# Software pipelining of the node-tile loops in `project` and `gates`: preparing the next pair of row tiles ahead of the current pair's logits

A Trainium2 kernel in raw Bass, reviewed for correctness before it was run.

## The reference

~~~python
import numpy as np
import jax
import jax.numpy as jnp
def _softmax(x, axis=-1):
    return jax.nn.softmax(x, axis=axis)
def _gelu(x):
    return jax.nn.gelu(x, approximate=True)
def _silu(x):
    return jax.nn.silu(x)
def _sigmoid(x):
    return jax.nn.sigmoid(x)
def _layernorm(x, axis=-1, eps=1e-05):
    m = jnp.mean(x, axis=axis, keepdims=True)
    v = jnp.var(x, axis=axis, keepdims=True)
    return (x - m) / jnp.sqrt(v + eps)
def _scatter_add(tgt, idx, src, axis=0):
    return tgt.at[idx].add(src)
def _segment_sum(src, seg, n):
    return jax.ops.segment_sum(src, seg, n)
kernel_name = 'mk_gnn_ffn_d2_gnn_r8_ecdbe1'
def setup_inputs(seed: int=0):
    np.random.seed(seed)
    _w = jnp.asarray
    def _rec_inputs():
        import jax
        import jax.numpy as jnp
        _gk = jax.random.key(seed)
        x = -0.0001126 + 1 * jax.random.normal(jax.random.fold_in(_gk, 1), (3750, 256), jnp.float32)
        src = jax.random.randint(jax.random.fold_in(_gk, 2), (60000,), 0, 3750, jnp.int32)
        dst = jax.random.randint(jax.random.fold_in(_gk, 3), (60000,), 0, 3750, jnp.int32)
        _o = jnp.argsort(dst, stable=True)
        src = src[_o]
        dst = dst[_o]
        edge_type_8 = jax.random.randint(jax.random.fold_in(_gk, 13), (60000,), 0, 8, jnp.int32)
        return (x, src, dst, edge_type_8)
    x, src, dst, edge_type_8 = _rec_inputs()
    def _L0_gnn_setup():
        import jax, jax.numpy as jnp
        import numpy as np
        N_NODES = 3750
        N_EDGES = 60000
        IN_FEAT = 256
        OUT_FEAT = 256
        N_RELS = 8
        N_HEADS = 4
        HEAD_DIM = OUT_FEAT // N_HEADS
        LEAKY_SLOPE = 0.2
        key = jax.random.key(seed)
        ks = jax.random.split(key, 8)
        inputs = jax.random.normal(ks[0], (N_NODES, IN_FEAT), dtype=jnp.float32)
        conv_weights = jax.random.normal(ks[1], (N_RELS, N_HEADS, IN_FEAT, HEAD_DIM), dtype=jnp.float32) * (1.0 / np.sqrt(IN_FEAT))
        attn_l = jax.random.normal(ks[2], (N_RELS, N_HEADS, HEAD_DIM), dtype=jnp.float32) * 0.1
        attn_r = jax.random.normal(ks[3], (N_RELS, N_HEADS, HEAD_DIM), dtype=jnp.float32) * 0.1
        h_bias = jax.random.normal(ks[4], (OUT_FEAT,), dtype=jnp.float32) * 0.02
        edge_src = jax.random.randint(ks[5], (N_EDGES,), 0, N_NODES, dtype=jnp.int32)
        edge_dst = jax.random.randint(ks[6], (N_EDGES,), 0, N_NODES, dtype=jnp.int32)
        edge_type = jax.random.randint(ks[7], (N_EDGES,), 0, N_RELS, dtype=jnp.int32)
        return {'inputs': inputs, 'conv_weights': conv_weights, 'attn_l': attn_l, 'attn_r': attn_r, 'h_bias': h_bias, 'edge_src': edge_src, 'edge_dst': edge_dst, 'edge_type': edge_type}
    _L0_gnn_all = _L0_gnn_setup()
    _L0_gnn_in = {k: v for k, v in _L0_gnn_all.items() if k in ('conv_weights', 'attn_l', 'attn_r', 'h_bias')}
    del _L0_gnn_all
    def _L0_ffn_setup():
        import jax, jax.numpy as jnp
        import numpy as np
        E = 8
        K = 2
        D = 256
        H = 512
        DOUT = 256
        EPS = 1e-05
        key = jax.random.key(seed)
        ks = jax.random.split(key, 9)
        s = 0.02
        return {'x': jax.random.normal(ks[0], (4, 1024, D), jnp.float32), 'gamma': 1.0 + 0.05 * jax.random.normal(ks[1], (D,), jnp.float32), 'beta': 0.05 * jax.random.normal(ks[2], (D,), jnp.float32), 'Wr': 0.01 * jax.random.normal(ks[3], (D, E), jnp.float32), 'br': jnp.zeros((E,), jnp.float32), 'W1': s * jax.random.normal(ks[4], (E, D, H), jnp.float32), 'b1': s * jax.random.normal(ks[5], (E, H), jnp.float32), 'W2': s * jax.random.normal(ks[6], (E, H, DOUT), jnp.float32), 'b2': s * jax.random.normal(ks[7], (E, DOUT), jnp.float32)}
    _L0_ffn_all = _L0_ffn_setup()
    _L0_ffn_in = {k: v for k, v in _L0_ffn_all.items() if k in ('gamma', 'beta', 'Wr', 'br', 'W1', 'b1', 'W2', 'b2')}
    del _L0_ffn_all
    def _L1_gnn_setup():
        import jax, jax.numpy as jnp
        import numpy as np
        N_ENT = 6250
        N_EDGE = 62500
        D = 256
        H1, C1 = (8, 64)
        NEG_SLOPE = 0.2
        LN_EPS = 1e-05
        def _gat_conv(x, edge_index, W, att_src, att_dst, bias, heads, out_ch, concat):
            n = x.shape[0]
            loops = jnp.arange(n)
            src = jnp.concatenate([edge_index[0], loops])
            dst = jnp.concatenate([edge_index[1], loops])
            h = (x @ W).reshape(n, heads, out_ch)
            a_src = jnp.sum(h * att_src[None], axis=-1)
            a_dst = jnp.sum(h * att_dst[None], axis=-1)
            e = jax.nn.leaky_relu(a_src[src] + a_dst[dst], NEG_SLOPE)
            m = jax.lax.stop_gradient(jax.ops.segment_max(e, dst, num_segments=n))
            p = jnp.exp(e - m[dst])
            denom = jax.ops.segment_sum(p, dst, num_segments=n)
            alpha = p / denom[dst]
            out = jax.ops.segment_sum(h[src] * alpha[..., None], dst, num_segments=n)
            out = out.reshape(n, heads * out_ch) if concat else out.mean(axis=1)
            return out + bias
        key = jax.random.key(seed)
        ks = jax.random.split(key, 12)
        s = 0.05
        return {'edge_index': jax.random.randint(ks[0], (2, N_EDGE), 0, N_ENT), 'x': jax.random.normal(ks[1], (N_ENT, D), dtype=jnp.float32), 'ln_w': jnp.ones((D,), jnp.float32), 'ln_b': jnp.zeros((D,), jnp.float32), 'W1': jax.random.normal(ks[2], (D, H1 * C1), dtype=jnp.float32) * s, 'att_src1': jax.random.normal(ks[3], (H1, C1), dtype=jnp.float32) * s, 'att_dst1': jax.random.normal(ks[4], (H1, C1), dtype=jnp.float32) * s, 'b1': jnp.zeros((H1 * C1,), jnp.float32), 'W2': jax.random.normal(ks[5], (H1 * C1, D), dtype=jnp.float32) * s, 'att_src2': jax.random.normal(ks[6], (1, D), dtype=jnp.float32) * s, 'att_dst2': jax.random.normal(ks[7], (1, D), dtype=jnp.float32) * s, 'b2': jnp.zeros((D,), jnp.float32)}
    _L1_gnn_all = _L1_gnn_setup()
    _L1_gnn_in = {k: v for k, v in _L1_gnn_all.items() if k in ('ln_w', 'ln_b', 'W1', 'att_src1', 'att_dst1', 'b1', 'W2', 'att_src2', 'att_dst2', 'b2')}
    del _L1_gnn_all
    def _L1_ffn_setup():
        import jax, jax.numpy as jnp
        import numpy as np
        BN_EPS = 0.001
        def _bn(h, g, b, m, v):
            return g * (h - m) * jax.lax.rsqrt(v + BN_EPS) + b
        key = jax.random.key(seed)
        ks = jax.random.split(key, 8)
        B, F, Df = (256, 64, 256)
        E, H, D = (8, 256, 256)
        s1 = 1.0 / np.sqrt(Df)
        s2 = 1.0 / np.sqrt(H)
        return {'x': jax.random.normal(ks[0], (B, F, Df), jnp.float32), 'Wr': jax.random.normal(ks[1], (Df, E), jnp.float32) * s1, 'br': jnp.zeros((E,), jnp.float32), 'W1': jax.random.normal(ks[2], (E, Df, H), jnp.float32) * s1, 'b1': jnp.zeros((E, H), jnp.float32), 'g1': jnp.ones((E, H), jnp.float32), 'be1': jnp.zeros((E, H), jnp.float32), 'm1': jnp.zeros((E, H), jnp.float32), 'v1': jnp.ones((E, H), jnp.float32), 'W2': jax.random.normal(ks[3], (E, H, H), jnp.float32) * s2, 'b2': jnp.zeros((E, H), jnp.float32), 'g2': jnp.ones((E, H), jnp.float32), 'be2': jnp.zeros((E, H), jnp.float32), 'm2': jnp.zeros((E, H), jnp.float32), 'v2': jnp.ones((E, H), jnp.float32), 'Wo': jax.random.normal(ks[4], (E, H, D), jnp.float32) * s2, 'bo': jnp.zeros((E, D), jnp.float32)}
    _L1_ffn_all = _L1_ffn_setup()
    _L1_ffn_in = {k: v for k, v in _L1_ffn_all.items() if k in ('Wr', 'br', 'W1', 'b1', 'g1', 'be1', 'm1', 'v1', 'W2', 'b2', 'g2', 'be2', 'm2', 'v2', 'Wo', 'bo')}
    del _L1_ffn_all
    return {'x': x, 'src': src, 'dst': dst, 'edge_type_8': edge_type_8, 'L0_gnn_conv_weights': _L0_gnn_in['conv_weights'], 'L0_gnn_attn_l': _L0_gnn_in['attn_l'], 'L0_gnn_attn_r': _L0_gnn_in['attn_r'], 'L0_gnn_h_bias': _L0_gnn_in['h_bias'], 'L0_ffn_gamma': _L0_ffn_in['gamma'], 'L0_ffn_beta': _L0_ffn_in['beta'], 'L0_ffn_Wr': _L0_ffn_in['Wr'], 'L0_ffn_br': _L0_ffn_in['br'], 'L0_ffn_W1': _L0_ffn_in['W1'], 'L0_ffn_b1': _L0_ffn_in['b1'], 'L0_ffn_W2': _L0_ffn_in['W2'], 'L0_ffn_b2': _L0_ffn_in['b2'], 'L1_gnn_ln_w': _L1_gnn_in['ln_w'], 'L1_gnn_ln_b': _L1_gnn_in['ln_b'], 'L1_gnn_W1': _L1_gnn_in['W1'], 'L1_gnn_att_src1': _L1_gnn_in['att_src1'], 'L1_gnn_att_dst1': _L1_gnn_in['att_dst1'], 'L1_gnn_b1': _L1_gnn_in['b1'], 'L1_gnn_W2': _L1_gnn_in['W2'], 'L1_gnn_att_src2': _L1_gnn_in['att_src2'], 'L1_gnn_att_dst2': _L1_gnn_in['att_dst2'], 'L1_gnn_b2': _L1_gnn_in['b2'], 'L1_ffn_Wr': _L1_ffn_in['Wr'], 'L1_ffn_br': _L1_ffn_in['br'], 'L1_ffn_W1': _L1_ffn_in['W1'], 'L1_ffn_b1': _L1_ffn_in['b1'], 'L1_ffn_g1': _L1_ffn_in['g1'], 'L1_ffn_be1': _L1_ffn_in['be1'], 'L1_ffn_m1': _L1_ffn_in['m1'], 'L1_ffn_v1': _L1_ffn_in['v1'], 'L1_ffn_W2': _L1_ffn_in['W2'], 'L1_ffn_b2': _L1_ffn_in['b2'], 'L1_ffn_g2': _L1_ffn_in['g2'], 'L1_ffn_be2': _L1_ffn_in['be2'], 'L1_ffn_m2': _L1_ffn_in['m2'], 'L1_ffn_v2': _L1_ffn_in['v2'], 'L1_ffn_Wo': _L1_ffn_in['Wo'], 'L1_ffn_bo': _L1_ffn_in['bo']}
def reference(x, src, dst, edge_type_8, L0_gnn_conv_weights, L0_gnn_attn_l, L0_gnn_attn_r, L0_gnn_h_bias, L0_ffn_gamma, L0_ffn_beta, L0_ffn_Wr, L0_ffn_br, L0_ffn_W1, L0_ffn_b1, L0_ffn_W2, L0_ffn_b2, L1_gnn_ln_w, L1_gnn_ln_b, L1_gnn_W1, L1_gnn_att_src1, L1_gnn_att_dst1, L1_gnn_b1, L1_gnn_W2, L1_gnn_att_src2, L1_gnn_att_dst2, L1_gnn_b2, L1_ffn_Wr, L1_ffn_br, L1_ffn_W1, L1_ffn_b1, L1_ffn_g1, L1_ffn_be1, L1_ffn_m1, L1_ffn_v1, L1_ffn_W2, L1_ffn_b2, L1_ffn_g2, L1_ffn_be2, L1_ffn_m2, L1_ffn_v2, L1_ffn_Wo, L1_ffn_bo):
    import jax
    import jax.numpy as jnp
    def _L0_gnn_ref(inputs, conv_weights, attn_l, attn_r, h_bias, edge_src, edge_dst, edge_type):
        import jax, jax.numpy as jnp
        import numpy as np
        N_NODES = 3750
        N_EDGES = 60000
        IN_FEAT = 256
        OUT_FEAT = 256
        N_RELS = 8
        N_HEADS = 4
        HEAD_DIM = OUT_FEAT // N_HEADS
        LEAKY_SLOPE = 0.2
        feat_all = jnp.einsum('ni,rhid->rnhd', inputs, conv_weights)
        feat_src_e = feat_all[edge_type, edge_src]
        feat_dst_e = feat_all[edge_type, edge_dst]
        el = jnp.sum(feat_src_e * attn_l[edge_type], axis=-1)
        er = jnp.sum(feat_dst_e * attn_r[edge_type], axis=-1)
        e = jax.nn.leaky_relu(el + er, negative_slope=LEAKY_SLOPE)
        m = jax.ops.segment_max(e, edge_dst, num_segments=N_NODES)
        ex = jnp.exp(e - m[edge_dst])
        denom = jax.ops.segment_sum(ex, edge_dst, num_segments=N_NODES)
        alpha = ex / denom[edge_dst]
        h = jax.ops.segment_sum(alpha[..., None] * feat_src_e, edge_dst, num_segments=N_NODES)
        h = h.reshape(N_NODES, OUT_FEAT) + h_bias
        return h
    def _L0_ffn_ref(x, gamma, beta, Wr, br, W1, b1, W2, b2):
        import jax, jax.numpy as jnp
        import numpy as np
        E = 8
        K = 2
        D = 256
        H = 512
        DOUT = 256
        EPS = 1e-05
        mu = jnp.mean(x, axis=-1, keepdims=True)
        var = jnp.mean(jnp.square(x - mu), axis=-1, keepdims=True)
        xn = (x - mu) * jax.lax.rsqrt(var + EPS) * gamma + beta
        logits = jnp.einsum('bsd,de->bse', xn, Wr) + br
        top_vals, top_idx = jax.lax.top_k(logits, K)
        w = jax.nn.softmax(top_vals, axis=-1)
        w_full = jnp.einsum('bsk,bske->bse', w, jax.nn.one_hot(top_idx, E, dtype=w.dtype))
        y = jnp.zeros(x.shape[:-1] + (DOUT,), x.dtype)
        for e in range(E):
            h = jax.nn.gelu(jnp.einsum('bsd,dh->bsh', xn, W1[e]) + b1[e], approximate=False)
            y_e = jnp.einsum('bsh,hd->bsd', h, W2[e]) + b2[e]
            y = y + y_e * w_full[..., e, None]
        return y
    def _L1_gnn_ref(edge_index, x, ln_w, ln_b, W1, att_src1, att_dst1, b1, W2, att_src2, att_dst2, b2):
        import jax, jax.numpy as jnp
        import numpy as np
        N_ENT = 6250
        N_EDGE = 62500
        D = 256
        H1, C1 = (8, 64)
        NEG_SLOPE = 0.2
        LN_EPS = 1e-05
        def _gat_conv(x, edge_index, W, att_src, att_dst, bias, heads, out_ch, concat):
            n = x.shape[0]
            loops = jnp.arange(n)
            src = jnp.concatenate([edge_index[0], loops])
            dst = jnp.concatenate([edge_index[1], loops])
            h = (x @ W).reshape(n, heads, out_ch)
            a_src = jnp.sum(h * att_src[None], axis=-1)
            a_dst = jnp.sum(h * att_dst[None], axis=-1)
            e = jax.nn.leaky_relu(a_src[src] + a_dst[dst], NEG_SLOPE)
            m = jax.lax.stop_gradient(jax.ops.segment_max(e, dst, num_segments=n))
            p = jnp.exp(e - m[dst])
            denom = jax.ops.segment_sum(p, dst, num_segments=n)
            alpha = p / denom[dst]
            out = jax.ops.segment_sum(h[src] * alpha[..., None], dst, num_segments=n)
            out = out.reshape(n, heads * out_ch) if concat else out.mean(axis=1)
            return out + bias
        mu = jnp.mean(x, axis=-1, keepdims=True)
        var = jnp.var(x, axis=-1, keepdims=True)
        h = (x - mu) / jnp.sqrt(var + LN_EPS) * ln_w + ln_b
        h = jax.nn.elu(_gat_conv(h, edge_index, W1, att_src1, att_dst1, b1, H1, C1, True))
        return _gat_conv(h, edge_index, W2, att_src2, att_dst2, b2, 1, D, False)
    def _L1_ffn_ref(x, Wr, br, W1, b1, g1, be1, m1, v1, W2, b2, g2, be2, m2, v2, Wo, bo):
        import jax, jax.numpy as jnp
        import numpy as np
        BN_EPS = 0.001
        def _bn(h, g, b, m, v):
            return g * (h - m) * jax.lax.rsqrt(v + BN_EPS) + b
        feat = jnp.mean(x, axis=0)
        w = jax.nn.softmax(feat @ Wr + br, axis=-1)
        h = jnp.einsum('bfd,edh->bfeh', x, W1) + b1
        h = jax.nn.relu(_bn(h, g1, be1, m1, v1))
        h = jnp.einsum('bfeh,ehk->bfek', h, W2) + b2
        h = jax.nn.relu(_bn(h, g2, be2, m2, v2))
        y = jnp.einsum('bfeh,ehd->bfed', h, Wo) + bo
        return jnp.einsum('bfed,fe->bfd', y, w)
    edge_index = jnp.stack([src, dst])
    x = x + _L0_gnn_ref(_layernorm(x, axis=-1), L0_gnn_conv_weights, L0_gnn_attn_l, L0_gnn_attn_r, L0_gnn_h_bias, src, dst, edge_type_8)
    x = x + _L0_ffn_ref(_layernorm(x, axis=-1)[None], L0_ffn_gamma, L0_ffn_beta, L0_ffn_Wr, L0_ffn_br, L0_ffn_W1, L0_ffn_b1, L0_ffn_W2, L0_ffn_b2)[0]
    x = x + _L1_gnn_ref(edge_index, _layernorm(x, axis=-1), L1_gnn_ln_w, L1_gnn_ln_b, L1_gnn_W1, L1_gnn_att_src1, L1_gnn_att_dst1, L1_gnn_b1, L1_gnn_W2, L1_gnn_att_src2, L1_gnn_att_dst2, L1_gnn_b2)
    x = x + _L1_ffn_ref(_layernorm(x, axis=-1)[None], L1_ffn_Wr, L1_ffn_br, L1_ffn_W1, L1_ffn_b1, L1_ffn_g1, L1_ffn_be1, L1_ffn_m1, L1_ffn_v1, L1_ffn_W2, L1_ffn_b2, L1_ffn_g2, L1_ffn_be2, L1_ffn_m2, L1_ffn_v2, L1_ffn_Wo, L1_ffn_bo)[0]
    return x
_drawn_inputs = setup_inputs
def setup_inputs(seed=0):
    import zlib
    import numpy as np
    out = dict(_drawn_inputs(seed))
    spreads = {'L0_ffn_br': (0.0, 0.1),
     'L1_gnn_ln_w': (1.0, 0.6),
     'L1_gnn_ln_b': (0.0, 0.1),
     'L1_gnn_b1': (0.0, 0.1),
     'L1_gnn_b2': (0.0, 0.1),
     'L1_ffn_br': (0.0, 0.538),
     'L1_ffn_b1': (0.0, 0.322),
     'L1_ffn_g1': (1.0, 0.2),
     'L1_ffn_be1': (0.0, 0.357),
     'L1_ffn_m1': (0.0, 0.335),
     'L1_ffn_v1': (1.0, 0.6),
     'L1_ffn_b2': (0.0, 0.1),
     'L1_ffn_g2': (1.0, 0.2),
     'L1_ffn_be2': (0.0, 0.281),
     'L1_ffn_m2': (0.0, 0.1),
     'L1_ffn_v2': (1.0, 0.6),
     'L1_ffn_bo': (0.0, 0.1)}
    factors = {'L0_ffn_gamma': 6.34,
     'L0_ffn_beta': 5.093,
     'L0_ffn_b1': 8.0,
     'L0_ffn_b2': 3.858,
     'L1_gnn_att_dst1': 8.0,
     'L1_gnn_att_src2': 6.311,
     'L1_gnn_att_dst2': 8.0}
    for name, (base, spread) in spreads.items():
        noise = np.random.default_rng([zlib.crc32(name.encode()), seed]).standard_normal(out[name].shape)
        drawn = base * np.exp(spread * noise) if base else spread * noise
        out[name] = jnp.asarray(drawn.astype(out[name].dtype))
    for name, factor in factors.items():
        out[name] = (out[name] * factor).astype(out[name].dtype)
    return out
~~~

## The kernel before

This version passed the check below.

Parts that the change does not touch are left out, as marked.

~~~python
from contextlib import ExitStack
import numpy as np
import concourse.bass as bass
from concourse import mybir
F32 = mybir.dt.float32
I32 = mybir.dt.int32
BF16 = mybir.dt.bfloat16
F32R = mybir.dt.float32r
U32 = mybir.dt.uint32
ALU = mybir.AluOpType
ACT = mybir.ActivationFunctionType
AX_X = mybir.AxisListType.X
ds = bass.ds
P = 128
N, D, E, R = 3750, 256, 60000, 8
T = -(-N // P)
NP = T * P
LAST = N - (T - 1) * P
COLS = 512
ROWS = -(-E // COLS)
TAIL = E - (ROWS - 1) * COLS
KB = COLS // P
C = ROWS * KB
G = 2
CU = -(-E // (P * G)) * G
CG = CU // G
STEPS = CG + T - 1
FAR = 1.0e30
SLOPE = 0.2
EPS = 1e-5
STOP = 99
CT = 3
CN = CT * P
NB = T // CT // 2
XBLOCKS = (2 * NP + R * (CN - 1)) // CN
BATCH = 5
U = 12
RING = 4
BUFS = 3
LAG = 2
LOW = 2 * P
HIGH = NP // LOW
LB = 47
assert NP % LOW == 0 and CU % LB == 0
assert CU % (2 * BATCH) == 0 and STEPS % U == 0 and U % RING == 0 and U % BUFS == 0 and T % 2 == 0 and XBLOCKS % 2 == 1
class Steps:
    def __init__(self, engine, sem, base=0):
        self.engine, self.sem, self.base, self.n = engine, sem, base, 0
    def __call__(self, ins):
        ins.then_inc(self.sem, 1)
        self.n += 1
        self.engine.wait_ge(self.sem, self.base + self.n)
        return ins
class Phase:
# ... lines 55 to 66 left out
    def sb(self, name, shape, dt=F32):
        return self.ctx.enter_context(self.nc.sbuf_tensor(f"{self.name}_{name}", shape, dt))
    def ps(self, name, shape, dt=F32):
        return self.ctx.enter_context(self.nc.psum_tensor(f"{self.name}_{name}", shape, dt))
    def sem(self, name):
        self.sems.append(self.ctx.enter_context(self.nc.semaphore(f"{self.name}_{name}")))
        return self.sems[-1]
    def gathers(self, g, n, what="landed"):
        return [g.ctx.enter_context(self.nc.semaphore(f"{self.name}_{what}{u}")) for u in range(n)]
# ... lines 76 to 89 left out
def node_stats(nc, g, name, twice, loads=(), alloc=None, update=None):
    with Phase(nc, name + "_stats") as ph:
# ... lines 92 to 102 left out
        def _(dve):
# ... lines 104 to 108 left out
            with dve.Fori(0, T) as t:
                nc.vector.bn_stats(raw[:, ds(t, 1), :].rearrange("p a s -> p (a s)"),
                                   g.x[:, ds(t, 1), :].rearrange("p a f -> p (a f)")).then_inc(step, 1)
            link = Steps(dve, step, base + T)
            dve.wait_ge(step, base + T)
            half, square = stat[:, :, 0], stat[:, :, 1]
            link(nc.vector.tensor_tensor(half, raw[:, :, 1], raw[:, :, 4], ALU.add))
# ... lines 116 to 138 left out
def setup(nc, g, x, src, dst, etype, src_low):
    with Phase(nc, "setup") as ph:
# ... lines 141 to 182 left out
        def _(pool):
# ... lines 184 to 186 left out
            nc.gpsimd.memset(typa[:, :], 0).then_inc(filled, 1)
            nc.gpsimd.iota(g.pcol[:, :], [[0, 1]], base=0, channel_multiplier=1,
                           allow_small_or_imprecise_dtypes=True).then_inc(made, 1)
            nc.gpsimd.iota(g.nodes[:, :], [[1, NP]], base=0, channel_multiplier=0,
                           allow_small_or_imprecise_dtypes=True).then_inc(made, 1)
            nc.gpsimd.iota(key[:, :], [[1, KB // G]], base=0, channel_multiplier=KB // G,
                           allow_small_or_imprecise_dtypes=True).then_inc(made, 1)
        @block.vector
        def _(dve):
            link = Steps(dve, step)
            dve.wait_ge(made, 3)
            nc.vector.tensor_scalar(g.ident[:, :], g.nodes[:, 0:P], g.pcol[:, 0:1], None, ALU.is_equal).then_inc(identr, 1)
# ... lines 199 to 251 left out
def node_starts(nc, g, spreads):
    with Phase(nc, "starts") as ph:
# ... lines 254 to 263 left out
        pp = ph.ps("pp", [P, 2, 64])
        zeroed, cleared, step, onehots, counted, hist_ready, summed = (
            sem(s) for s in ("zeroed", "cleared", "step", "onehots", "counted", "hist_ready", "summed"))
        block = ph.block()
        n_zero = 0
# ... lines 269 to 271 left out
        def _(sp):
            sp.wait_ge(cleared, 1)
            for spread in spreads:
                rows = spread[0:ROWS * COLS, :].rearrange("(r c) w -> r (c w)", c=COLS)
                for at in range(0, COLS * spread.shape[1], 4096):
                    size = min(4096, COLS * spread.shape[1] - at)
                    sp.dma_start(rows[:, at:at + size], zeros[:, 0:size]).then_inc(zeroed, 16)
            sp.wait_ge(zeroed, 16 * n_zero)
        @block.vector
        def _(dve):
            link = Steps(dve, step)
            nc.vector.memset(zeros[:, :], 0.0).then_inc(cleared, 1)
            link(nc.vector.memset(hist[:, :], 0.0))
# ... lines 285 to 318 left out
        def _(pe):
# ... lines 320 to 325 left out
            pe.wait_ge(hist_ready, 1)
            nc.tensor.matmul(pp[:, 0, 0:T], less[:, :], hist[:, :], start=True, stop=True)
            nc.tensor.matmul(pp[:, 1, 0:T], ones[:, :], hist[:, :], start=True, stop=True).then_inc(summed, 1)
def project(nc, g, name, kc, f, heads, w, wload, attload, prep, features, table, tabs, tabd, xt, selfloop, extra):
    hw = f // heads
    na = 2 * heads
    keep = xt is not None
    with Phase(nc, name) as ph:
# ... lines 334 to 336 left out
        wa = sb("wa", [P, kc, na])
        rows = [sb(f"rows{u}", [P, kc * P]) for u in range(2)]
        turned = [sb(f"turned{u}", [P, kc, P]) for u in range(2)]
        stage = [sb(f"stage{u}", [P, f]) for u in range(2)] if features else None
# ... lines 341 to 343 left out
        fp = [ph.ps(f"fp{u}", [P, 512]) for u in range(2)] if features else None
        wsem, step, folded = sem("weights"), sem("step"), sem("folded")
        rows_turned, turned_ready = sem("rows_turned"), sem("turned_ready")
        logits_done, feats_done, logits_free, feats_free = sem("logits_done"), sem("feats_done"), sem("logits_free"), sem("feats_free")
        staged_l = sem("staged_l")
        stored = [sem(f"stored{u}") for u in range(2)]
        stage_free = sem("stage_free")
        ex = extra(ph)
        block = ph.block()
        nload = len(wload(w)) + len(attload(att_b)) + len(ex.loads)
        stores = (1 if tabs is not None else 0) + 1 + (1 if features else 0)
        post = (3 if selfloop else 1) + (1 if keep else 0) + (0 if tabs is not None else 1)
        @block.sync
        def _(sp):
            with nc.allow_non_contiguous_dma(reason="weights"):
                for out, src in wload(w) + attload(att_b) + ex.loads:
                    sp.dma_start(out, src).then_inc(wsem, 16)
            with sp.Fori(0, T // 2) as i:
                for u in range(2):
                    t = i * 2 + u
                    sp.wait_ge(staged_l, t + 1)
                    if tabs is not None:
                        sp.dma_start(tabs[ds(t * P, P), :], lstage[u][:, 0:heads]).then_inc(stored[u], 16)
                    sp.dma_start(tabd[ds(t * P, P), :], lstage[u][:, heads:heads + tabd.shape[1]]).then_inc(stored[u], 16)
                    if features:
                        sp.wait_ge(feats_free, t + 3)
                        sp.dma_start(table[ds(t * P, P), :], stage[u][:, :]).then_inc(stored[u], 16)
                for u in range(2):
                    sp.wait_ge(stored[u], (i + 1) * (16 * stores))
                    sp.sem_inc(stage_free, 1)
        @block.gpsimd
        def _(pool):
            ex.clear(pool)
            with pool.Fori(0, T // 2) as i:
                for u in range(2):
                    ex.load(pool, i, u)
        @block.vector
        def _(dve):
            link = Steps(dve, step)
            dve.wait_ge(wsem, 16 * nload)
            for k in range(kc):
                for s in range(2):
                    link(nc.vector.tensor_tensor(prod[:, :], w[:, k, :], att_b[:, s, :], ALU.mult))
                    link(nc.vector.tensor_reduce(wa[:, k, s * heads:(s + 1) * heads],
                                                 prod[:, :].rearrange("p (h d) -> p h d", d=hw), AX_X, ALU.add))
            dve.sem_inc(folded, 1)
            dve.sem_inc(logits_free, 2)
            if hasattr(ex, "own_free"):
                dve.sem_inc(ex.own_free, 2)
            base = link.n
            per = 2 * (ex.steps + post)
            with dve.Fori(0, T // 2) as i:
                link = Steps(dve, step, i * per + base)
                prep(dve, ex, link, i, rows)
                assert link.n == 2 * ex.steps, link.n
                for u in range(2):
                    t = i * 2 + u
                    dve.wait_ge(rows_turned, t + 1)
                    nc.vector.tensor_copy(turned[u][:, :, :], tp[u][:, :, :]).then_inc(turned_ready, 1)
                for u in range(2):
                    t = i * 2 + u
                    if keep:
                        dve.wait_ge(turned_ready, t + 1)
                        link(nc.vector.tensor_copy(xt[:, :, ds(t * P, P)], turned[u][:, :, :]))
                    dve.wait_ge(logits_done, t + 1)
                    dve.wait_ge(stage_free, t + 1)
                    link(nc.vector.tensor_copy(lstage[u][:, 0:na], lp[u][:, 0:na]))
                    if selfloop:
                        a, b, c = (lstage[u][:, s * heads:(s + 1) * heads] for s in range(3))
                        link(nc.vector.tensor_tensor(c, a, b, ALU.add))
                        link(nc.vector.scalar_tensor_tensor(out=c, in0=c, scalar=SLOPE, in1=c, op0=ALU.mult, op1=ALU.max))
                    if tabs is None:
                        link(nc.vector.tensor_copy(g.look[:, ds(t, 1), 0:heads].rearrange("p a h -> p (a h)"), lstage[u][:, 0:heads]))
                    dve.sem_inc(staged_l, 1)
                    dve.sem_inc(logits_free, 1)
        @block.scalar
        def _(act):
            act.sem_inc(feats_free, 2)
            act.sem_inc(stage_free, 2)
            ex.fill(act)
            if features or hasattr(ex, "own_free"):
                with act.Fori(0, T // 2) as i:
                    ex.activate(act, i)
                    for u in range(2):
                        if features:
                            t = i * 2 + u
                            act.wait_ge(stage_free, t + 1)
                            act.wait_ge(feats_done, t + 1)
                            nc.scalar.copy(stage[u][:, :], fp[u][:, 0:f]).then_inc(feats_free, 1)
        @block.tensor
        def _(pe):
            pe.wait_ge(folded, 1)
            with pe.Fori(0, T // 2) as i:
                for u in range(2):
                    pe.wait_ge(ex.rows_ready, i * 2 + (u + 1))
                    for k in range(kc):
                        ins = nc.tensor.transpose(tp[u][:, k, :], rows[u][:, k * P:(k + 1) * P], g.ident[:, :])
                    ins.then_inc(rows_turned, 1)
                for u in range(2):
                    t = i * 2 + u
                    pe.wait_ge(turned_ready, t + 1)
                    pe.wait_ge(logits_free, t + 1)
                    for k in range(kc):
                        ins = nc.tensor.matmul(lp[u][:, 0:na], turned[u][:, k, :], wa[:, k, :], start=(k == 0), stop=(k == kc - 1))
                    ins.then_inc(logits_done, 1)
                if features:
                    for u in range(2):
                        pe.wait_ge(feats_free, i * 2 + (u + 1))
                        for k in range(kc):
                            ins = nc.tensor.matmul(fp[u][:, 0:f], turned[u][:, k, :], w[:, k, :], start=(k == 0), stop=(k == kc - 1))
                        ins.then_inc(feats_done, 1)
def edge_alphas(nc, g, name, heads, dwidth, selfloop, typed, tabs, tabd, spread, src_low, feats, alpha):
    with Phase(nc, name + "_logits") as ph:
        sb, sem = ph.sb, ph.sem
        eb = sb("eb", [P, C, heads])
# ... lines 459 to 477 left out
        scattered, inited = ph.gathers(g, 2, "placed")
        step, spread_loaded, rows_loaded = sem("step"), sem("spread_loaded"), sem("rows_loaded")
        turned, untangled = sem("turned"), sem("untangled")
        ends_ready, ends_turned, rows_done, carry_turned = sem("ends_ready"), sem("ends_turned"), sem("rows_done"), sem("carry_turned")
# ... lines 482 to 487 left out
        def _(sp):
            sp.dma_start(node_rows[:, :, :], tabd.rearrange("(t p) w -> p t w", p=P)).then_inc(rows_loaded, 16)
            sp.wait_ge(scattered, 16 * T)
            for part in range(dwidth // dpart):
                sp.wait_ge(spread_free, part + 1)
                with nc.allow_non_contiguous_dma(reason="some columns of the rows"):
                    sp.dma_start(spr[:, :, :], spread[0:ROWS * COLS, part * dpart:(part + 1) * dpart].rearrange("(r c) w -> r c w", c=COLS)
                                 ).then_inc(spread_loaded, 16)
# ... lines 496 to 542 left out
        def _(dve):
            link = Steps(dve, step)
            dve.sem_inc(spread_free, 1)
            if typed:
                link(nc.vector.memset(eb[:, CU:C, :], 0.0))
            dve.wait_ge(inited, 16)
            for r in range(R if typed else 1):
# ... lines 550 to 552 left out
                for a, out in enumerate(outs):
                    col = r * heads + a
                    nc.vector.tensor_tensor_scan(out, g.same[:, 0:COLS], spr[:, :, col % dpart], init[:, col:col + 1],
                                                 ALU.mult, ALU.add).then_inc(step, 1)
                    link.n += 1
                dve.wait_ge(step, link.n)
                if (r + 1) * heads % dpart == 0:
                    dve.sem_inc(spread_free, 1)
# ... lines 561 to 577 left out
            def scans(gaps, rowgaps, op0, op1, start, rnd):
                ahead, back = gaps[:, 0:COLS], gaps[:, COLS:0:-1]
                def both(init):
                    for h in range(heads):
                        nc.vector.tensor_tensor_scan(fw[:, h, :], ahead, ea[:, h, :], init(0, h), op0, op1).then_inc(step, 1)
                        nc.vector.tensor_tensor_scan(bw[:, h, ::-1], back, ea[:, h, ::-1], init(1, h), op0, op1).then_inc(step, 1)
                        link.n += 2
                    dve.wait_ge(step, link.base + link.n)
                both(lambda s, h: start)
                link(nc.vector.tensor_copy(ends[:, 0, :], fw[:, :, COLS - 1]))
# ... lines 588 to 662 left out
BLK = 8
BLOCKS = C // BLK
assert C % BLK == 0 and BLOCKS % 2 == 1
class LookedUp:
# ... lines 667 to 717 left out
    def vector(self, dve):
# ... lines 719 to 735 left out
        def make(n, i, u):
            dve.wait_ge(self.loaded[u], (i + 1) * 16)
            dve.wait_ge(self.looked, (n + 1) * self.steps)
            dve.sem_inc(self.chose, 1)
            for k in range(2):
# ... lines 741 to 749 left out
        def select(m, b):
            dve.wait_ge(self.picked, m + 1)
            dve.wait_ge(self.reduced, m + 1)
            dve.wait_ge(self.looked, m + (2 * self.steps + 1))
            nc.vector.tensor_tensor(self.chosen[b][:, :, :, :].rearrange("p b t h -> p (b t) h"),
                                    self.ps[b][:, 0:self.lc * HIGH * heads].rearrange("p (a h) -> p a h", h=heads),
# ... lines 756 to 834 left out
def edge_messages(nc, g, name, heads, f, selfloop, idx, table, alpha, acc):
    na = heads if selfloop else 0
    hw = f // heads
    with Phase(nc, name + "_messages") as ph:
# ... lines 839 to 847 left out
        block = ph.block()
        def steps(engine, i, lag=0):
            regs = [engine.alloc_register(f"{name}_walk{r}") for r in range(2 * (U + lag))]
            engine.load(regs, g.walk[0:1, ds(i * U + (LAG - lag), U + lag), :].rearrange("p s a -> p (s a)"))
            return [(engine.snap(regs[2 * u], min_val=0, max_val=CG - 1), engine.snap(regs[2 * u + 1], min_val=0, max_val=T - 1))
                    for u in range(U + lag)]
        @block.scalar
        def _(act):
            with act.Fori(0, STEPS // U) as i:
                walk = steps(act, i)
                for u in range(U):
                    n, (c, _) = i * U + u, walk[u]
# ... lines 860 to 874 left out
        def _(dve):
# ... lines 876 to 899 left out
            with dve.Fori(0, STEPS // U) as i:
                walk = steps(dve, i, LAG)
                for u in range(U):
                    n, (c, t) = i * U + u, walk[u + LAG]
# ... lines 904 to 911 left out
        def _(pe):
            with pe.Fori(0, STEPS // U) as i:
                walk = steps(pe, i) if na else None
                for u in range(U):
                    n, at = i * U + u, u % BUFS
# ... lines 917 to 929 left out
class PlainTile:
    def __init__(self, ph, steps, consts=(), zeroed=None):
        self.zeroed = zeroed
        if zeroed is not None:
            self.zeros = ph.sb("zeros", [4 * XBLOCKS, 16 * D])
            self.cleared, self.filled = ph.sem("zeros_ready"), ph.sem("zeros_stored")
        self.steps = steps
        self.rows_ready = ph.sem("rows_ready")
        self.tiles = [ph.sb(f"const{n}", [P, c.shape[0]]) for n, c in enumerate(consts)]
# ... lines 939 to 953 left out
class LoadedTile(PlainTile):
    def __init__(self, ph, g, steps, consts, table):
        super().__init__(ph, steps, consts)
        width = table.shape[1]
        self.table = table
# ... lines 959 to 967 left out
    def activate(self, act, i):
        for u in range(2):
            act.wait_ge(self.neg_ready, i * 2 + (u + 1))
            act.activation(self.neg[u][:, :], self.neg[u][:, :], ACT.Exp).then_inc(self.exp_done, 1)
def add_self_loop(nc, link, ex, out, own, acc, heads, f):
    hw = f // heads
    link(nc.vector.tensor_scalar(ex.aself[:, 0:heads], acc[:, f:f + heads], -1.0, 1.0, ALU.mult, ALU.add))
    link(nc.vector.tensor_tensor(own.rearrange("p (h d) -> p h d", d=hw), own.rearrange("p (h d) -> p h d", d=hw),
                                 ex.aself[:, 0:heads].rearrange("p (h a) -> p h a", a=1).to_broadcast([P, heads, hw]), ALU.mult))
    link(nc.vector.tensor_tensor(out, own, acc[:, 0:f], ALU.add))
def gates(nc, g, name, scaled, wr, br, top2, xn, xt, wts, bo, slots):
    with Phase(nc, name + "_gates") as ph:
        sb, sem = ph.sb, ph.sem
        wr_s = sb("wr", [P, 2, R])
        consts = [sb(f"const{n}", [P, c.shape[0]]) for n, c in enumerate((*scaled, br))]
        rows = [sb(f"rows{u}", [P, D]) for u in range(2)]
        turned = [sb(f"turned{u}", [P, 2, P]) for u in range(2)]
        lg, sel = sb("lg", [P, T, R]), sb("sel", [P, T, R])
        best = sb("best", [P, T])
        tp = [ph.ps(f"tp{u}", [P, 2, P]) for u in range(2)]
        lp = [ph.ps(f"lp{u}", [P, 512]) for u in range(2)]
        wsem, step, exp_ready, exp_done = sem("weights"), sem("step"), sem("exp_ready"), sem("exp_done")
        rows_ready, rows_turned, kept, turned_ready, logits_done, logits_taken = (
            sem(s) for s in ("rows_ready", "rows_turned", "kept", "turned_ready", "logits_done", "logits_taken"))
# ... lines 992 to 1018 left out
        def _(act):
            with act.Fori(0, T // 2) as i:
                for u in range(2):
                    t = i * 2 + u
                    if top2:
                        act.wait_ge(rows_ready, t + 1)
                        nc.scalar.copy(xn[:, ds(t, 1), :].rearrange("p a f -> p (a f)"), rows[u][:, :]).then_inc(kept, 1)
                    else:
                        act.wait_ge(turned_ready, t + 1)
                        nc.scalar.copy(xt.high[:, :, ds(t * P, P)], turned[u][:, :, :]).then_inc(kept, 1)
            act.wait_ge(exp_ready, 1)
            nc.scalar.activation(lg[:, :, :], lg[:, :, :], ACT.Exp).then_inc(exp_done, 1)
        @block.tensor
        def _(pe):
            pe.wait_ge(wsem, 16 * nload)
            with pe.Fori(0, T // 2) as i:
                for u in range(2):
                    t = i * 2 + u
                    pe.wait_ge(rows_ready, t + 1)
                    pe.wait_ge(kept, t + 1)
                    for k in range(2):
                        ins = nc.tensor.transpose(tp[u][:, k, :], rows[u][:, k * P:(k + 1) * P], g.ident[:, :])
                    ins.then_inc(rows_turned, 1)
                for u in range(2):
                    t = i * 2 + u
                    pe.wait_ge(turned_ready, t + 1)
                    pe.wait_ge(logits_taken, t + 1)
                    for k in range(2):
                        ins = nc.tensor.matmul(lp[u][:, 0:R], turned[u][:, k, :], wr_s[:, k, :], start=(k == 0), stop=(k == 1))
                    ins.then_inc(logits_done, 1)
            if top2:
                out.tensor(pe)
            else:
                with pe.Fori(0, T // 2) as i:
                    for u in range(2):
                        pe.wait_ge(here_ready, i * 2 + (u + 1))
                        nc.tensor.transpose(wp[u][:, :], here[u][:, :], g.ident[:, :]).then_inc(wt_turned, 1)
                    for u in range(2):
                        t = i * 2 + u
                        pe.wait_ge(wtt_ready, t + 1)
                        pe.wait_ge(bias_added, t + 1)
                        nc.tensor.matmul(bp[u][:, 0:D], wtt[u][:, :], bo_s[:, :], start=True, stop=True).then_inc(bias_done, 1)
        @block.vector
        def _(dve):
            dve.wait_ge(wsem, 16 * nload)
            dve.sem_inc(kept, 2)
            dve.sem_inc(logits_taken, 2)
            per = 1 + len(scaled)
            with dve.Fori(0, T // 2) as i:
                link = Steps(dve, step, i * (2 * per))
                for u in range(2):
                    dve.wait_ge(kept, i * 2 + (u + 1))
                    normed(nc, g, link, rows[u][:, :], i * 2 + u)
                    for const, op in zip(consts, (ALU.mult, ALU.add) if scaled else ()):
                        link(nc.vector.tensor_tensor(rows[u][:, :], rows[u][:, :], const[:, :], op))
                    dve.sem_inc(rows_ready, 1)
                for u in range(2):
                    t = i * 2 + u
                    dve.wait_ge(rows_turned, t + 1)
                    nc.vector.tensor_copy(turned[u][:, :, :], tp[u][:, :, :]).then_inc(turned_ready, 1)
                for u in range(2):
                    t = i * 2 + u
                    dve.wait_ge(logits_done, t + 1)
                    nc.vector.tensor_tensor(lg[:, ds(t, 1), :].rearrange("p a e -> p (a e)"), lp[u][:, 0:R], consts[-1][:, :],
                                            ALU.add).then_inc(logits_taken, 1)
                    if not top2:
                        dve.wait_ge(kept, t + 3)
                        nc.vector.tensor_tensor(xt.low[:, :, ds(t * P, P)], turned[u][:, :, :],
                                                xt.high[:, :, ds(t * P, P)].bitcast(F32), ALU.subtract).then_inc(lowered, 1)
            dve.wait_ge(logits_taken, T + 2)
            link = Steps(dve, step, T * per)
            link(nc.vector.tensor_reduce(best[:, :], lg[:, :, :], AX_X, ALU.max))
            if top2:
                def lowest(onehot, value):
                    link(nc.vector.tensor_tensor(onehot[:, :, :], lg[:, :, :], each(value[:, :]), ALU.not_equal))
                    link(nc.vector.tensor_scalar(onehot[:, :, :], onehot[:, :, :], float(R), None, ALU.mult))
                    link(nc.vector.tensor_tensor(onehot[:, :, :], onehot[:, :, :], number, ALU.add))
                    link(nc.vector.tensor_reduce(place[:, :], onehot[:, :, :], AX_X, ALU.min))
                    link(nc.vector.tensor_tensor(onehot[:, :, :], number, each(place[:, :]), ALU.is_equal))
                place = out.place
                lowest(one, best)
                link(nc.vector.tensor_tensor(sel[:, :, :], lg[:, :, :], each(best[:, :]), ALU.subtract))
                link(nc.vector.tensor_scalar(two[:, :, :], one[:, :, :], -FAR, None, ALU.mult))
                link(nc.vector.tensor_tensor(lg[:, :, :], sel[:, :, :], two[:, :, :], ALU.add))
                link(nc.vector.tensor_reduce(best[:, :], lg[:, :, :], AX_X, ALU.max))
                lowest(two, best)
                link(nc.vector.tensor_copy(lg[:, :, 0], best[:, :]))
                dve.sem_inc(exp_ready, 1)
                dve.wait_ge(exp_done, 1)
                link(nc.vector.tensor_scalar(best[:, :], lg[:, :, 0], 1.0, None, ALU.add))
                link(nc.vector.reciprocal(wts[:, 0, :], best[:, :]))
                link(nc.vector.tensor_tensor(wts[:, 1, :], lg[:, :, 0], wts[:, 0, :], ALU.mult))
                out.vector(dve, link, one, two, sel)
            else:
                link(nc.vector.tensor_tensor(lg[:, :, :], lg[:, :, :], each(best[:, :]), ALU.subtract))
                dve.sem_inc(exp_ready, 1)
                dve.wait_ge(exp_done, 1)
                link(nc.vector.tensor_reduce(best[:, :], lg[:, :, :], AX_X, ALU.add))
                link(nc.vector.reciprocal(best[:, :], best[:, :]))
                link(nc.vector.tensor_tensor(wt[:, :, :], lg[:, :, :], each(best[:, :]), ALU.mult))
                link(nc.vector.tensor_copy(wts[:, :, :].rearrange("p e t -> p t e"), wt[:, :, :]))
                dve.sem_inc(bias_added, 2)
                with dve.Fori(0, T // 2) as i:
                    for u in range(2):
                        nc.vector.tensor_copy(here[u][:, :], wt[:, ds(i * 2 + u, 1), :].rearrange("p a e -> p (a e)")).then_inc(here_ready, 1)
                    for u in range(2):
                        dve.wait_ge(wt_turned, i * 2 + (u + 1))
                        nc.vector.tensor_copy(wtt[u][:, :], wp[u][:, :]).then_inc(wtt_ready, 1)
                    for u in range(2):
# ... lines 1128 to 1132 left out
class Slots:
# ... lines 1134 to 1145 left out
    def tensor(self, pe):
        pe.wait_ge(self.both_ready, 1)
        flat = self.both[:, :, :].rearrange("p t e -> p (t e)")
        self.nc.tensor.matmul(self.counts[:, 0, 0:T * R], self.less[:, :], flat, start=True, stop=True)
        self.nc.tensor.matmul(self.counts[:, 1, 0:T * R], self.ones[:, :], flat, start=True, stop=True).then_inc(self.counted, 1)
    def vector(self, dve, link, one, two, sel):
        nc, g = self.nc, self.g
# ... lines 1153 to 1189 left out
def sparse_experts(nc, g, b1, b2, w1, w2, rows_in, rows_out, plan):
    m1 = w1.shape[2] // P
    with Phase(nc, "sparse") as ph:
# ... lines 1193 to 1197 left out
        b2s = sb("b2", [P, R, D])
        rows = [sb(f"rows{u}", [P, CT, D]) for u in range(2)]
        turned = [Split(sb, f"turned{u}", [P, 2, CN]) for u in range(2)]
        hid = [sb(f"hid{u}", [P, m1, CN]) for u in range(2)]
# ... lines 1202 to 1215 left out
        def expert(engine, n):
            reg = engine.alloc_register(f"sparse_expert{expert.count}")
            expert.count += 1
            engine.load(reg, plan[0:1, ds(n, 1)])
            return engine.snap(reg, min_val=0, max_val=R - 1)
        expert.count = 0
        @block.sync
        def _(sp):
# ... lines 1224 to 1226 left out
            def load(n, u, free):
                e = expert(sp, n)
                if free:
                    sp.wait_ge(rows_turned, n - 1)
                sp.dma_start(rows[u][:, :, :], rows_in[ds(n * CN, CN), :].rearrange("(t p) f -> p t f", p=P)).then_inc(rows_loaded[u], 16)
                if free:
                    sp.wait_ge(w1_split, n - 1)
# ... lines 1234 to 1237 left out
            def store(n, u):
                sp.wait_ge(y_ready, (n + 2) * CT)
                sp.dma_start(rows_out[ds(n * CN, CN), :].rearrange("(t p) f -> p t f", p=P), ys[u][:, :, :]).then_inc(stored[u], 16)
            load(0, 0, False)
            load(1, 1, False)
            load(2, 0, True)
            with sp.Fori(1, last // 2) as i:
                for u in range(2):
                    load(i * 2 + (u + 1), 1 - u, True)
                    store(i * 2 + (u - 2), u)
            for n in range(last - 2, last + 1):
# ... lines 1249 to 1252 left out
        def _(pe):
            def turn(n, i, u):
                pe.wait_ge(rows_loaded[u], (i + 1) * 16)
                pe.wait_ge(turned_ready, n + 1)
                for j in range(CT):
                    for k in range(2):
                        ins = nc.tensor.transpose(tp[:, k, j * P:(j + 1) * P], rows[u][:, j, k * P:(k + 1) * P], g.ident[:, :])
                ins.then_inc(rows_turned, 1)
            def first(n, i, u):
# ... lines 1262 to 1299 left out
        def _(act):
# ... lines 1301 to 1321 left out
            act.wait_ge(b1_ready, 1)
            round1(0, 0, 0, False)
            round1(1, 0, 1, False)
            round2(0, 0, 0)
# ... lines 1326 to 1566 left out
class NormParams:
    ready = 4
    EPS = 1e-3
# ... lines 1570 to 1622 left out
class Persistent:
    def __init__(self, ctx, nc):
        def sb(name, shape, dt=F32):
            return ctx.enter_context(nc.sbuf_tensor(name, shape, dt))
# ... lines 1627 to 1642 left out
def gnn_ffn(nc, x, src, dst, edge_type_8, w, out, stop=99):
    table0 = nc.dram_tensor("table0", [NP, R * D], F32).ap()
    tabs0 = nc.dram_tensor("tabs0", [NP, R * 4], F32).ap()
    tabd0 = nc.dram_tensor("tabd0", [NP, R * 4], F32).ap()
    table1 = nc.dram_tensor("table1", [NP, 512], F32).ap()
    tabd1 = nc.dram_tensor("tabd1", [NP, 16], F32).ap()
    table2 = nc.dram_tensor("table2", [NP, D], F32).ap()
    tabd2 = nc.dram_tensor("tabd2", [NP, 2], F32).ap()
    spread0, spread1, spread2 = (nc.dram_tensor(f"spread{l}", [ROWS * COLS + NP, width], F32).ap()
                                 for l, width in enumerate((R * 4, 16, 2)))
    xrows, yrows = (nc.dram_tensor(s, [XBLOCKS * CN, D], F32).ap() for s in ("xrows", "yrows"))
    src_low = nc.dram_tensor("src_low", [ROWS * COLS], BF16).ap()
    with ExitStack() as ctx:
# ... lines 1656 to 1659 left out
        node_starts(nc, g, [spread0, spread1, spread2])
        def normed_pair(dve, ex, link, i, rows, scaled=None):
            for u in range(2):
                normed(nc, g, link, rows[u][:, :], i * 2 + u)
# ... lines 1664 to 1669 left out
        with ExitStack() as c0:
            alpha0 = c0.enter_context(nc.sbuf_tensor("alpha0", [P, C, 4], F32))
            with ExitStack() as c00:
                w0 = c00.enter_context(nc.sbuf_tensor("w0", [P, 2, R * D], F32))
                rt0 = c00.enter_context(nc.sbuf_tensor("rt0", [P, 2, NP], F32))
# ... lines 1675 to 1681 left out
            acc0 = c0.enter_context(nc.sbuf_tensor("acc0", [P, T, D], F32))
# ... lines 1683 to 1690 left out
        with ExitStack() as c0:
            slot = c0.enter_context(nc.sbuf_tensor("slot", [P, 2, T], I32))
            wts0 = c0.enter_context(nc.sbuf_tensor("wts0", [P, 2, T], F32))
            plan = c0.enter_context(nc.sbuf_tensor("plan", [1, XBLOCKS], I32))
            with nc.sbuf_tensor("xn", [P, T, D], F32) as xn:
# ... lines 1696 to 1703 left out
        with ExitStack() as c1:
            alpha1 = c1.enter_context(nc.sbuf_tensor("alpha1", [P, C, 8], F32))
            with ExitStack() as c11:
                w1 = c11.enter_context(nc.sbuf_tensor("w1", [P, 2, 512], F32))
# ... lines 1708 to 1713 left out
            acc1 = c1.enter_context(nc.sbuf_tensor("acc1", [P, T, 520], F32))
            edge_messages(nc, g, "e1", 8, 512, True, g.srci, table1, alpha1, acc1)
            def prep_p2(dve, ex, link, i, rows):
                for u in range(2):
                    t, row, neg = i * 2 + u, rows[u][:, :], ex.neg[u][:, :]
                    dve.wait_ge(ex.landed[u], (i + 1) * 16)
                    add_self_loop(nc, link, ex, row, ex.own[u][:, :], acc1[:, ds(t, 1), :].rearrange("p a f -> p (a f)"), 8, 512)
                    dve.sem_inc(ex.own_free, 1)
# ... lines 1722 to 1725 left out
                for u in range(2):
                    dve.wait_ge(ex.exp_done, i * 2 + (u + 1))
                    link(nc.vector.tensor_tensor(rows[u][:, :], rows[u][:, :], ex.neg[u][:, :], ALU.add))
                    dve.sem_inc(ex.rows_ready, 1)
            w2 = c1.enter_context(nc.sbuf_tensor("w2", [P, 4, D], F32))
# ... lines 1731 to 1734 left out
        with ExitStack() as c2:
            alpha2 = c2.enter_context(nc.sbuf_tensor("alpha2", [P, C, 1], F32))
            edge_alphas(nc, g, "e2", 1, 2, True, False, None, tabd2, spread2, src_low, None, alpha2)
            acc2 = c2.enter_context(nc.sbuf_tensor("acc2", [P, T, D + 1], F32))
            edge_messages(nc, g, "e2", 1, D, True, g.srci, table2, alpha2, acc2)
            aself2 = c2.enter_context(nc.sbuf_tensor("aself2", [P, T, 1], F32))
# ... lines 1741 to 1749 left out
        with ExitStack() as c3:
            xt1 = Split(lambda *a: c3.enter_context(nc.sbuf_tensor(*a)), "xt1", [P, 2, NP])
            wts1 = c3.enter_context(nc.sbuf_tensor("wts1", [P, R, T], F32))
# ... lines 1753 to 1757 left out
_INS = ["x", "src", "dst", "edge_type_8"]
_WEIGHTS = ["L0_gnn_conv_weights", "L0_gnn_attn_l", "L0_gnn_attn_r", "L0_gnn_h_bias", "L0_ffn_gamma", "L0_ffn_beta",
# ... lines 1760 to 1764 left out
def kernel(**inputs):
# ... lines 1766 to 1771 left out
    for name in _INS + _WEIGHTS:
        a = _np.ascontiguousarray(inputs[name])
        arrays[f"in_{name}_dram"] = a
        args[name] = nc.dram_tensor(f"in_{name}_dram", a.shape, _mybir.dt.from_np(a.dtype), kind="ExternalInput").ap()
    out = nc.dram_tensor("out_0_dram", (N, D), _mybir.dt.float32, kind="ExternalOutput").ap()
# ... lines 1777 to 1780 left out
~~~

## The change

The change lets VectorE prepare the row tiles of pair i+1 while TensorE is still busy with the logit and feature matmuls of pair i. The first pair is prepared before the loop. Each loop trip then evacuates the transposes, prepares the next pair and drains the logits, and the last pair is peeled off without a preparation. `Steps` bases are recomputed so that the chained waits on `step` follow the new order.

~~~diff
--- before.py
+++ after.py
@@ -390,17 +390,17 @@
             dve.sem_inc(logits_free, 2)
             if hasattr(ex, "own_free"):
                 dve.sem_inc(ex.own_free, 2)
             base = link.n
-            per = 2 * (ex.steps + post)
-            with dve.Fori(0, T // 2) as i:
-                link = Steps(dve, step, i * per + base)
-                prep(dve, ex, link, i, rows)
-                assert link.n == 2 * ex.steps, link.n
+            prep(dve, ex, link, 0, rows)
+            assert link.n == base + 2 * ex.steps, link.n
+            def pair(i, link, more):
                 for u in range(2):
                     t = i * 2 + u
                     dve.wait_ge(rows_turned, t + 1)
                     nc.vector.tensor_copy(turned[u][:, :, :], tp[u][:, :, :]).then_inc(turned_ready, 1)
+                if more:
+                    prep(dve, ex, link, i + 1, rows)
                 for u in range(2):
                     t = i * 2 + u
                     if keep:
                         dve.wait_ge(turned_ready, t + 1)
@@ -415,8 +415,14 @@
                     if tabs is None:
                         link(nc.vector.tensor_copy(g.look[:, ds(t, 1), 0:heads].rearrange("p a h -> p (a h)"), lstage[u][:, 0:heads]))
                     dve.sem_inc(staged_l, 1)
                     dve.sem_inc(logits_free, 1)
+                return link.n
+            base = link.n
+            with dve.Fori(0, T // 2 - 1) as i:
+                n = pair(i, Steps(dve, step, i * (2 * (ex.steps + post)) + base), True)
+                assert n == 2 * (ex.steps + post), n
+            pair(T // 2 - 1, Steps(dve, step, (T // 2 - 1) * (2 * (ex.steps + post)) + base), False)
         @block.scalar
         def _(act):
             act.sem_inc(feats_free, 2)
             act.sem_inc(stage_free, 2)
@@ -1063,20 +1069,22 @@
             dve.wait_ge(wsem, 16 * nload)
             dve.sem_inc(kept, 2)
             dve.sem_inc(logits_taken, 2)
             per = 1 + len(scaled)
-            with dve.Fori(0, T // 2) as i:
-                link = Steps(dve, step, i * (2 * per))
+            def norm(i, link):
                 for u in range(2):
                     dve.wait_ge(kept, i * 2 + (u + 1))
                     normed(nc, g, link, rows[u][:, :], i * 2 + u)
                     for const, op in zip(consts, (ALU.mult, ALU.add) if scaled else ()):
                         link(nc.vector.tensor_tensor(rows[u][:, :], rows[u][:, :], const[:, :], op))
                     dve.sem_inc(rows_ready, 1)
+            def pair(i, link):
                 for u in range(2):
                     t = i * 2 + u
                     dve.wait_ge(rows_turned, t + 1)
                     nc.vector.tensor_copy(turned[u][:, :, :], tp[u][:, :, :]).then_inc(turned_ready, 1)
+                if link:
+                    norm(i + 1, link)
                 for u in range(2):
                     t = i * 2 + u
                     dve.wait_ge(logits_done, t + 1)
                     nc.vector.tensor_tensor(lg[:, ds(t, 1), :].rearrange("p a e -> p (a e)"), lp[u][:, 0:R], consts[-1][:, :],
@@ -1084,8 +1092,12 @@
                     if not top2:
                         dve.wait_ge(kept, t + 3)
                         nc.vector.tensor_tensor(xt.low[:, :, ds(t * P, P)], turned[u][:, :, :],
                                                 xt.high[:, :, ds(t * P, P)].bitcast(F32), ALU.subtract).then_inc(lowered, 1)
+            norm(0, Steps(dve, step))
+            with dve.Fori(0, T // 2 - 1) as i:
+                pair(i, Steps(dve, step, (i + 1) * (2 * per)))
+            pair(T // 2 - 1, None)
             dve.wait_ge(logits_taken, T + 2)
             link = Steps(dve, step, T * per)
             link(nc.vector.tensor_reduce(best[:, :], lg[:, :, :], AX_X, ALU.max))
             if top2:
~~~

## The check

The check is the build for the chip, then a run in the instruction-level simulator with its race detector on. The run must end, and the outputs must be finite and agree with the reference within bounds. The ways it can end:

A. it passes
B. a data race: two accesses to the same memory (SBUF, PSUM or DRAM) that nothing orders, a PSUM bank conflict among them
C. a semaphore race: a wait that different increments can meet, or an increment or clear that is not ordered with a wait and can change what the wait sees
D. deadlock or hang: instructions wait on each other for ever, whether the build finds the cycle, the simulator stops, or the run times out
E. NaN or inf turns up in an output or on the way
F. wrong values: finite, but they differ from the reference by more than the check allows
G. a read of memory that was never written or still holds another tile's data, or an access out of bounds
H. the build refuses the kernel: no space, an operand or instruction that the hardware rules do not allow, or a check of the builder such as low-precision accumulation
I. the chip stops the program with an error

## The review, before the run

**`step` counts in `project`.** `prep(dve, ex, link, 0, rows)` runs on the folding link. `base = link.n` is then taken again, so it includes `2 * ex.steps`. Each trip adds `2 * ex.steps` in `prep` and `2 * post` in the drain, which matches the stride and is asserted. T is 30, so there are 14 trips, and the peeled call starts at 14 strides. Safe.

**`step` counts in `gates`.** `norm(0)` ends at `2 * per`, and trip i starts at `(i + 1) * (2 * per)`. Fifteen norms end at `T * per`, the base used after the loop. `if link:` sees a plain object, which is truthy, or `None`. Safe.

**`rows[u]`.** TensorE reads it in the transposes. `pair` waits `rows_turned` for both u before `prep(i + 1)` or `norm(i + 1)` rewrites it. With top2, ScalarE also reads it for `xn`. `norm(i + 1)` waits `kept >= 2i+3+u`, and with the initial 2 that means tile 2i+u was copied. Safe.

**`tp[u]`.** TensorE rewrites it for pair i+1 only after its own wait on `turned_ready` for pair i. Safe.

**`lp[u]`.** The `logits_free` and `logits_taken` thresholds for pair i+1 still require the drain of pair i. Safe.

**PSUM banks.** Transposes of pair i+1 may now run while VectorE reads `lp` of pair i, which was impossible before. In `gates`, `lp` is `[P, 512]` fp32, a full 2 KiB bank each, and the two 1 KiB `tp` tiles precede it. They do not share a bank with `lp`, padded or not. The `project` declarations are not shown; `fp` there is also bank-sized.

**Deadlock through `prep_p2`.** `prep(i + 1)` waits `exp_done`, so ScalarE must first finish the feature copies of pair i.
- Those copies need `feats_done` of pair i, which needs `turned_ready` (already given) and `logits_free >= 2i+u+1` (2i+2 is available).
- They need `stage_free >= 2i+u+1`, which SP supplies after pair i-1.
- Neither needs pair i's logits drain, so no cycle forms.
- `own_free` reaches 2i+4 after `prep(i)`, enough for the next loads.

**Deadlock in `gates` without top2.** `norm(i + 1)` waits for ScalarE's `xt.high` copy. That copy needs only `turned_ready`, issued just before. Safe.

**`turned[u]` against other engines.** The copy for pair i+1 waits `rows_turned`. TensorE issues those transposes after all of pair i's matmuls. ScalarE's read of pair i is covered by the `kept` wait. With `keep`, the `xt` copy is linked. Safe.

**`turned[u]` on VectorE, without top2: the place that deserves the least trust.** The `xt.low` subtraction reads `turned[u]` and only increments `lowered`.
- Formerly the linked `normed` of the next pair stood between that read and the next write. Waiting for it also waited out the subtraction.
- Now the next trip goes straight to `nc.vector.tensor_copy(turned[u][:, :, :], tp[u][:, :, :])`.
- `rows_turned` for that trip can be met before the subtraction ends, because `norm(i + 1)` precedes it. No semaphore covers this pair of accesses.
- What remains is VectorE's program order: an earlier read, then a later write on one in-order engine.
- The Trainium skill's "VectorE: DVE Perf Modes" says the next op starts only once the pipe empties, and that the measured stale results are reads after writes. This hazard is the opposite kind.
- A detector that demands a semaphore for every same-engine conflict would report it. One that honours in-order reads would not.

**Indices and operands.** `(i + 1) * 2 + u` tops out at 29. Integer arguments to `ds` already occur in the sparse phase. `wsem` is awaited before the early preparation, so weights and constants have landed. Every tile is written before it is read.

**Numerics.** The same operations run on the same operands, so results do not change.

Chances: A 0.60, B 0.27, C 0.03, D 0.04, E 0.01, F 0.02, G 0.01, H 0.02, I 0.00.

Forecast: A

## The result

The version failed with a data race.

~~~text
RaceCondition: Single-core race (core 0)
WRITE(f1_gates_turned0) without proper synchronization with prior op READ(f1_gates_turned0) which is DVE instruction #5144, but this WRITE is only synchronized with DVE instructions through #5142.
Prior Instruction I-10227 : DVE TensorTensor out=[dt.float32r@xt1_low_set:R[DVE_tmp_10234][[7680, 128], [3840, 2], [1, 128]]] in=[dt.float32@f1_gates_turned0_set:[[256, 128], [1, 256]], dt.float32@xt1_high_set:R[DVE_tmp_10232][[7680, 128], [3840, 2], [1, 128]]] op=AluOpType.subtract  update:S[f1_gates_lowered]++1
Current Instruction I-10171 : DVE TensorCopy wait:S[f1_gates_rows_turned]>=R[DVE_tmp_10168] out=[dt.float32@f1_gates_turned0_set:[[256, 128], [1, 256]]] in=[dt.float32@f1_gates_tp0_set:[[256, 128], [1, 256]]]  update:S[f1_gates_turned_ready]++1
~~~

## The repair

A later version passed the same check. Against the failing version:

~~~diff
--- before.py
+++ after.py
@@ -1075,30 +1075,34 @@
                     dve.wait_ge(kept, i * 2 + (u + 1))
                     normed(nc, g, link, rows[u][:, :], i * 2 + u)
                     for const, op in zip(consts, (ALU.mult, ALU.add) if scaled else ()):
                         link(nc.vector.tensor_tensor(rows[u][:, :], rows[u][:, :], const[:, :], op))
                     dve.sem_inc(rows_ready, 1)
             def pair(i, link):
                 for u in range(2):
                     t = i * 2 + u
                     dve.wait_ge(rows_turned, t + 1)
+                    if not top2:
+                        dve.wait_ge(lowered, t + 1)
                     nc.vector.tensor_copy(turned[u][:, :, :], tp[u][:, :, :]).then_inc(turned_ready, 1)
                 if link:
                     norm(i + 1, link)
                 for u in range(2):
                     t = i * 2 + u
                     dve.wait_ge(logits_done, t + 1)
                     nc.vector.tensor_tensor(lg[:, ds(t, 1), :].rearrange("p a e -> p (a e)"), lp[u][:, 0:R], consts[-1][:, :],
                                             ALU.add).then_inc(logits_taken, 1)
                     if not top2:
                         dve.wait_ge(kept, t + 3)
                         nc.vector.tensor_tensor(xt.low[:, :, ds(t * P, P)], turned[u][:, :, :],
                                                 xt.high[:, :, ds(t * P, P)].bitcast(F32), ALU.subtract).then_inc(lowered, 1)
+            if not top2:
+                dve.sem_inc(lowered, 2)
             norm(0, Steps(dve, step))
             with dve.Fori(0, T // 2 - 1) as i:
                 pair(i, Steps(dve, step, (i + 1) * (2 * per)))
             pair(T // 2 - 1, None)
             dve.wait_ge(logits_taken, T + 2)
             link = Steps(dve, step, T * per)
             link(nc.vector.tensor_reduce(best[:, :], lg[:, :, :], AX_X, ALU.max))
             if top2:
                 def lowest(onehot, value):
~~~

## Which parts matter

Each of these was run through the same check:

- only the part of the repair at lines 1084 to 1084 (from `nc.vector.tensor_copy(turned[u][:, :, :], tp[u][:, :, :]).then_inc(tur`) of the failing version: deadlocked ("DeadlockException: Deadlock detected! / simulate(): machine quiescent with 6 timeline(s) still parked — deadlock: /   core 0 I-10116: parked on SemWait { wait: SyncWait { sync_type: semaphore, id: 207, ant_name: Some("f1_gates_turned_ready"), wait_mode: sem_ge_reg, wait_value: None, wait_reg: Some("PE_tmp_10103") }, receive_overhead_ns: 12 }")
- only the part of the repair at lines 1096 to 1096 (from `norm(0, Steps(dve, step))`) of the failing version: failed with a data race, as before

## Why

**The lines.** The fault is in the half of `gates` that runs with `top2` false, here the phase `f1_gates`. VectorE touches `turned[u]` twice per trip:

- It writes it with `nc.vector.tensor_copy(turned[u][:, :, :], tp[u][:, :, :]).then_inc(turned_ready, 1)`.
- It reads it in the subtraction `nc.vector.tensor_tensor(xt.low[:, :, ds(t * P, P)], turned[u][:, :, :],` which ends in `.then_inc(lowered, 1)`.

The next trip writes the same two buffers again. In that trip the only waits ahead of the writes are on `rows_turned`.

**What ordered them before.** In the passing version each trip began with the normalisation of its own pair, through `link`. Every `link` call waits on `step` until its instruction completes. So after the previous trip's subtractions, VectorE waited for a later VectorE instruction before it rewrote `turned`. The check accepted that as covering the subtractions.

**What the change did.** `norm(i + 1, link)` now runs between the copies and the subtractions. After the subtractions the trip ends, and the next one goes straight to `dve.wait_ge(rows_turned, t + 1)` and the copy.

That wait does not bring the missing order. TensorE's transposes of pair i+1 depend on `rows_ready`, which `norm(i + 1)` raised before the subtractions. TensorE's earlier waits on `logits_taken` in pair i reach only pair i-1's drain.

**The message.** The read is I-10227 and the write I-10171. The read was emitted later in the body than the write, and both use registers of the loop, so the hazard is carried from one trip to the next.

The read is DVE #5144 and the write is ordered only through #5142. If only datapath instructions are counted, this fits exactly. The last linked operation of `norm` is #5142, the `lg` addition for `u` = 0 is #5143, and the subtraction for `u` = 0 is #5144. How the tool counts is not shown. `turned1` and the peeled last pair have the same gap by reading; the tool names only `turned0`.

**The repair.** Two additions are needed together.

- `dve.wait_ge(lowered, t + 1)` before the copy.
- `dve.sem_inc(lowered, 2)` before the loop.

With the seed of 2, finishing the subtraction of tile t' makes `lowered` equal t' + 3. The copy for tile t needs t + 1, so it needs t' = t - 2, the previous user of that buffer. The first pair passes on the seed alone.

The part runs confirm both. The wait alone deadlocked. In code order the waiter is VectorE's `lowered` wait ahead of its first copy, and the only increments shown come from subtractions later in the same VectorE stream. VectorE waits for itself. TensorE, parked on `f1_gates_turned_ready`, waits for the copy that VectorE never issues. The seed alone left the race as before, since the copy does not wait on `lowered` there.

The repair is a real ordering: the write now waits for the read's completion. It does not merely hide the access from the checker. The `if not top2` conditions only limit it to the branch that has the subtraction. The rewritten loop in `project` has no part in the fault. It is unchanged in the version that passed, and there the VectorE read of `turned[u]` into `xt` is linked.

**Not settled.** `lowered` already existed, and any wait on it in lines left out would now be met two increments sooner. The repaired version passed, so the check found no harm in that. Putting one linked VectorE instruction after the subtractions might also have served (not run).

## On a chip

Nothing shown settles whether a chip would go wrong: the Trainium skill's page "VectorE: DVE Perf Modes" reports measured stale data between two instructions of one engine only for a read after a write without a wait, and says one intervening VectorE operation removes that on VectorE. Here the order is a read before a write, and the code places at least one other VectorE instruction between the two for either buffer, so harm looks unlikely. The same page also says that a following instruction which is not held may start early, so program order alone is not shown to be a guarantee.

## The review in hindsight

The review found the exact pair of accesses, explained how the old linked `normed` had covered it, showed that `rows_turned` does not, and wrote "No semaphore covers this pair of accesses." It then chose another letter.

The step that failed is the choice after "One that honours in-order reads would not." The review named both kinds of detector and gave the milder one more weight, without a line of code or of the check to support it.

Printed code pointed the other way. `Steps` waits after every operation on its own engine, and `project` has VectorE wait on `turned_ready` before it reads a tile VectorE itself wrote. The change had moved away the only such waits between these two accesses.

The appeal to the skill page was also partial. That page says that an instruction which is not held starts before the pipe empties, and that the drain is no visibility fence. By the page's rule this copy would be held only if start quadrants differed, and the printed copies, additions and subtractions all start at partition 0.

The rest held up: the `step` counts, the deadlock analysis of both loops and the `project` hazards.

## What to carry to other kernels

When an operation with a chained wait is moved earlier in a loop, list every access on the same engine that its wait used to cover across the back edge. In this run the check reported a VectorE read followed by a VectorE write of the same buffer, with no wait that covered the read, although both were in one engine's program order. A new wait for a buffer to be free must be able to pass at the buffer's first use, or be left out there; here a seed of two for two buffers lets it pass, and without the seed this engine waited for its own later instruction. Check also every other wait on that semaphore, since the seed lets it be met sooner.
